# A change to a kernel

A Trainium2 kernel in raw Bass. Each change is traced through the code before it is run; then its result is given, and at the end why.

## The inputs

From the reference program:

~~~python
kernel_name = 'mk_decoder_postln_d1_seqx_r8_2e30d5'
~~~

The reference program's inputs, by name, type and shape:

~~~text
x: float32 [16, 128, 128]
ctx_1024: float32 [16, 77, 128]
L0_attn_norm_w: float32 [128]
L0_attn_in_proj_w: float32 [772, 128]
L0_attn_conv_w: float32 [512, 4]
L0_attn_conv_b: float32 [512]
L0_attn_A_log: float32 [4]
L0_attn_Dp: float32 [4]
L0_attn_dt_bias: float32 [4]
L0_attn_out_norm_w: float32 [256]
L0_attn_out_proj_w: float32 [128, 256]
L0_xattn_Wq_c: float32 [128, 128]
L0_xattn_bq_c: float32 [128]
L0_xattn_Wk_s: float32 [128, 128]
L0_xattn_bk_s: float32 [128]
L0_xattn_Wv_s: float32 [128, 128]
L0_xattn_bv_s: float32 [128]
L0_xattn_Wq_s: float32 [128, 128]
L0_xattn_bq_s: float32 [128]
L0_xattn_Wk_c: float32 [128, 128]
L0_xattn_bk_c: float32 [128]
L0_xattn_Wv_c: float32 [128, 128]
L0_xattn_bv_c: float32 [128]
L0_xattn_Wg: float32 [128, 256]
L0_xattn_bg: float32 [128]
L0_ffn_gate_W: float32 [128, 8]
L0_ffn_W1: float32 [8, 128, 64]
L0_ffn_b1: float32 [8, 64]
L0_ffn_W2: float32 [8, 64, 128]
L0_ffn_b2: float32 [8, 128]
L0_ffn_Ws1: float32 [128, 64]
L0_ffn_bs1: float32 [64]
L0_ffn_Ws2: float32 [64, 128]
L0_ffn_bs2: float32 [128]
L0_ffn_route_scale: float32 []
~~~

## The kernel

This version passes the check below. Parts that the changes do not touch are left out, as marked.

~~~python
import numpy as np
import concourse.bass as bass
from concourse import mybir
from contextlib import ExitStack
FP32 = mybir.dt.float32
BF16 = mybir.dt.bfloat16
ALU = mybir.AluOpType
ACT = mybir.ActivationFunctionType
AXIS = mybir.AxisListType
NB, L, D = 16, 128, 128
LS = 77
GB = 2
NG = NB // GB
T = GB * L
TS = GB * LS
DI, NH, HD = 256, 4, 64
# ... lines 17 to 21 left out
MAGIC = 12582912.0
FB = 4
NF = NB // FB
FT = FB * L
INV_SQRT_D = float(1.0 / np.sqrt(np.float32(D)))
# ... lines 27 to 32 left out
_ROWS = [("norm_w", D), ("out_norm_w", DI), ("Dp", NH), ("A_log", NH), ("dt_bias", NH),
         ("bg", 128), ("bv_s", 128), ("bv_c", 128), ("bs2", D), ("route_scale", 1)]
_CONSTS = [("ident", 128), ("upto", 128), ("after", 128), ("interp", 128), ("sel", (NE + 1) * 128), ("prio", E)]
# ... lines 36 to 44 left out
class Steps:
    def __init__(self, eng, sem):
        self.eng, self.sem, self.n = eng, sem, 0
    def mark(self, ins):
        ins.then_inc(self.sem, 1)
        self.n += 1
        return self.n
    def wait(self, count):
        self.eng.wait_ge(self.sem, count)
    def link(self, ins):
        self.wait(self.mark(ins))
def build(nc, x, ctxT, wpack, rpack, cpack, out):
    ctx = ExitStack()
    with ctx:
        def sb(name, shape, dt=FP32):
            return ctx.enter_context(nc.sbuf_tensor(name, shape, dt))
        def sem(name):
            return ctx.enter_context(nc.semaphore(name))
        def reach(eng, s, n):
            if n > 0:
                eng.wait_ge(s, n)
# ... lines 66 to 71 left out
        def r(name, rows=128):
            a, b = ROW[name]
            return R[0:rows, a:b]
        def c_(name, rows=128):
            a, b = CST[name]
            return C[0:rows, a:b]
        ident, upto, after = c_("ident"), c_("upto"), c_("after")
# ... lines 79 to 85 stand in the diff
        win_q = sb("win_q", [128, 772], BF16)
        wout_q = sb("wout_q", [128, 2, 128], BF16)
        low = sb("low", [128, 772])
        wsum = sb("wsum", [128, 2])
        wscale = sb("wscale", [128, 4])
        eps5_quarter = sb("eps5_quarter", [128, GB])
        a_exp = sb("a_exp", [128, NH])
# ... lines 93 to 101 left out
        x_all = sb("x_all", [128, NB, D])
        x_tok = sb("x_tok", [128, NB, DI])
        z_tok = sb("z_tok", [128, NB, DI])
        g_all = sb("g_all", [128, NB, L])
# ... lines 106 to 108 left out
        x1 = sb("x1", [128, NB, D])
        x2T = sb("x2T", [128, NB * L])
        x2b = x_all
        logit = sb("logit", [128, NB, E])
        u = sb("u", [128, GB, D])
        uc = sb("uc", [128, GB, D])
        junk = sb("junk", [128, GB, D])
        stats = sb("stats", [128, GB, 6])
        ms_x = sb("ms_x", [128, GB])
# ... lines 118 to 127 stand in the diff
        xs = sb("xs", [128, NC, GB, TAPS - 1 + L])
        acc = sb("acc", [128, NC, GB, L])
        xbc = sb("xbc", [128, NC, GB, L])
        dt_raw = sb("dt_raw", [128, GB, NH])
        v_dt = sb("v_dt", [128, GB * NH])
        na_dt = sb("na_dt", [128, GB * NH])
        e_dt = sb("e_dt", [128, GB * NH])
        l_dt = sb("l_dt", [128, GB * NH])
        seg = sb("seg", [128, GB, NH, L])
        ex = sb("ex", [128, GB, NH, L])
        u_dt = sb("u_dt", [128, GB, DI])
        y = sb("y", [128, GB, DI])
        junk_y = sb("junk_y", [128, GB, DI])
# ... lines 141 to 152 stand in the diff
        x_d = sb("x_d", [128, GB, DI])
        res1 = sb("res1", [128, GB, D])
        stats1 = sb("stats1", [128, GB, 6])
        mv1 = sb("mv1", [128, GB, 2])
        rstd1 = sb("rstd1", [128, GB])
        x1_s = sb("x1_s", [128, GB, D])
        x1T = sb("x1T", [128, GB, L])
# ... lines 160 to 176 left out
        e1T = sb("e1T", [KR, GB, L])
        e2 = sb("e2", [LS, GB, L])
        ipn = sb("ipn", [LS, GB, L])
        w2i = sb("w2i", [128, GB, L])
        eg = sb("eg", [128, GB, D])
        gt = sb("gt", [128, GB, D])
        s2c = sb("s2c", [128, GB, D])
        s2c_x1 = sb("s2c_x1", [128, GB, D])
        dif = sb("dif", [128, GB, D])
        res2 = sb("res2", [128, GB, D])
# ... lines 187 to 189 left out
        x2_s = sb("x2_s", [128, GB, D])
        x2T_s = sb("x2T_s", [128, GB, L])
# ... lines 192 to 197 left out
        gT = sb("gT", [3 * E, NB * L], BF16)
# ... lines 199 to 207 left out
        bank = [ctx.enter_context(nc.psum_tensor(f"bank{i}", [128, 512], FP32)) for i in range(8)]
        x0_in = sem("x0_in")
        x_in = sem("x_in")
        w_in = sem("w_in")
        w2_in = sem("w2_in")
        r_in = sem("r_in")
        c_in = sem("c_in")
        c2_in = sem("c2_in")
        act_steps = sem("act_steps")
        dve_steps = sem("dve_steps")
        pool_steps = sem("pool_steps")
        consts_ready = sem("consts_ready")
        ident_ready = sem("ident_ready")
        magic_ready = sem("magic_ready")
        wsum_ready = sem("wsum_ready")
        wsum_psum = sem("wsum_psum")
        win_ready = sem("win_ready")
        aexp_ready = sem("aexp_ready")
        bcol_ready = sem("bcol_ready")
        a_psum = sem("a_psum")
        attw_ready = sem("attw_ready")
        sel_ready = sem("sel_ready")
        score_ready = sem("score_ready")
        gt_att_ready = sem("gt_att_ready")
        res3_ready = sem("res3_ready")
        tap0_pool = sem("tap0_pool")
        xd_ready = sem("xd_ready")
# ... lines 235 to 251 stand in the diff
         eg_ready, rs_ready, dif_part, res2_ready, var2_ready, rstd2_ready, x2_ready, x2b_ready, x2t_psum,
         x2t_ready, logit_psum, logit_ready) = (sem(n) for n in (
            "p_psum vvs_psum p_ready vvs_ready vvc_psum vvc_ready s1_psum s2_psum nmx1_ready nmx2_ready "
            "e1_ready e2_ready e1n_ready ipn_ready e1t_psum w2i_psum e1t_ready w2i_ready o_psum s2c_ready "
            "eg_ready rs_ready dif_part res2_ready var2_ready rstd2_ready x2_ready x2b_ready x2t_psum "
            "x2t_ready logit_psum logit_ready").split())
        (gt_psum, gt_ready, h_psum, gb_psum, hid_ready, hs_ready, hg_ready, moe_psum, var3_ready, rstd3_ready,
         yout_ready) = (sem(n) for n in (
# ... lines 260 to 269 left out
        def main_loop(eng, steps, blocks, before=None, last_extras=()):
# ... lines 271 to 303 left out
            for g in range(NG):
                load_context(g)
            for g in range(NF):
                reach(sp, yout_ready, g + 1)
                sp.dma_start(out[bass.ds(g * FB, FB)].rearrange("b l d -> l b d"), y_out).then_inc(out_done, 16)
            reach(sp, out_done, 16 * NF)
# ... lines 310 to 333 stand in the diff
            def scaled_input(g):
# ... lines 335 to 346 stand in the diff
                reach(pool, y_psum, g)
                reach(pool, xtok_ready, g + 1)
                for j in range(GB):
                    pool.tensor_tensor(seg[:, j], upto.unsqueeze(1).to_broadcast([128, NH, L]),
                                       a_dt[:, batch(g, j), :].rearrange("p a h -> p (a h)").unsqueeze(2)
                                       .to_broadcast([128, NH, L]), ALU.mult).then_inc(seg_ready, 1)
# ... lines 353 to 361 left out
                reach(pool, xs_ready, 2 * g + 1)
                pool.tensor_scalar(acc[:, 1, :, :], xs[:, 1, :, TAPS - 1:],
                                   w("conv_w")[:, 2 * TAPS - 1:2 * TAPS], w("conv_b")[:, 1:2],
                                   ALU.mult, ALU.add).then_inc(tap0_pool, 1)
            def scaled_y(g):
                reach(pool, y_ready, g + 1)
# ... lines 368 to 378 stand in the diff
            def attention_residual(g):
                reach(pool, s2c_ready, GB * (g + 1))
                reach(pool, x1_ready, g + 1)
                reach(pool, res2_ready, g)
                pool.tensor_tensor(s2c_x1[:, :, :], s2c[:, :, :], x1[:, group(g), :], ALU.add).then_inc(rs_ready, 1)
            def second_rstd(g):
                reach(pool, var2_ready, g + 1)
                rstd(mv2, rstd2, neg_half[:, :], eps5, rstd2_ready)
            def expert_residual(g):
                reach(pool, x2_ready, g + 1)
                pool.tensor_tensor(x2b[:, group(g), :], x2_s[:, :, :],
                                   r("bs2").unsqueeze(1).to_broadcast([128, GB, D]), ALU.add).then_inc(x2b_ready, 1)
            pool.wait_ge(r_in, 16)
            pool.wait_ge(c_in, 16)
            pool.wait_ge(x0_in, 16)
            pool.wait_ge(w_in, 16)
            def later_inputs():
# ... lines 396 to 402 stand in the diff
                reach(pool, yout_ready, g)
                steps.link(pool.tensor_scalar(nm3[:, :], mv3[:, :, 0], -1.0, None, ALU.mult))
                steps.link(pool.tensor_tensor(rstd3[:, :], mv3[:, :, 1], eps5[:, :], ALU.add))
                steps.link(pool.tensor_tensor(rstd3[:, :], rstd3[:, :], neg_half4[:, :], ALU.pow))
                pool.tensor_tensor(nm3[:, :], nm3[:, :], rstd3[:, :], ALU.mult).then_inc(rstd3_ready, 1)
        @block.scalar
        def _(act):
            steps = Steps(act, act_steps)
            act.dma_start(R[:, :], rpack.rearrange("(a n) -> a n", a=1).to_broadcast([128, NROW])).then_inc(r_in, 16)
            act.dma_start(C[:, 0:C_FIRST], cpack[:, 0:C_FIRST]).then_inc(c_in, 16)
            act.dma_start(C[:, C_FIRST:NCST], cpack[:, C_FIRST:NCST]).then_inc(c2_in, 16)
            act.wait_ge(c_in, 16)
            act.activation(ident_bf[:, :], ident, ACT.Copy).then_inc(ident_ready, 1)
# ... lines 416 to 429 stand in the diff
            def evacuate_q(g):
                reach(act, q_psum, g + 1)
# ... lines 432 to 438 stand in the diff
                    reach(act, xs_ready, 2 * g + c // 2 + 1)
                    act.activation(acc[:, c, :, :], xs[:, c, :, TAPS - 1:], ACT.Identity,
                                   bias=w("conv_b")[:, c:c + 1],
                                   scale=w("conv_w")[:, c * TAPS + TAPS - 1:c * TAPS + TAPS]).then_inc(tap0_ready, 1)
            def gates(g):
                reach(act, v_ready, g)
                for j in range(GB):
                    reach(act, zd_psum, GB * g + j + 1)
                    act.activation(z_tok[:, batch(g, j), :], bank[j][:, 0:DI], ACT.Silu, scale=s_x[:, j:j + 1])
                    act.activation(dt_raw[:, j, :], bank[j][:, DI:DI + NH], ACT.Identity,
                                   scale=s_x[:, j:j + 1]).then_inc(zd_ready, 1)
# ... lines 450 to 456 left out
            def evacuate_x(g):
                reach(act, xt_psum, g + 1)
                act.activation(x_tok[:, group(g), :], bank[1][:, :].rearrange("p (b c) -> p b c", b=GB),
                               ACT.Copy).then_inc(xtok_ready, 1)
            def softplus_log(g):
                reach(act, v_ready, g + 1)
                reach(act, dt_ready, g)
                steps.link(act.activation(e_dt[:, :], na_dt[:, :], ACT.Exp))
                act.activation(l_dt[:, :], e_dt[:, :], ACT.Ln, bias=ones[:, 0:1]).then_inc(l_ready, 1)
            def silus(g):
                act.preload_act_table(ACT.Silu)
                gates(g)
                silu_xbc(g)
                act.preload_act_table_set("natural_log_exp_and_others")
            def decays(g):
                reach(act, y_psum, g)
                for j in range(GB):
# ... lines 474 to 480 stand in the diff
                    act.activation(junk_y[:, j, :], y[:, j, :], ACT.Square, scale=float(DI ** -0.5),
# ... lines 482 to 488 stand in the diff
            def y_evacuate(g):
# ... lines 490 to 496 stand in the diff
                reach(act, s2_psum, g)
                act.activation(x1T[:, :, :].rearrange("p b l -> p (b l)"), bank[4][:, 0:T], ACT.Copy).then_inc(x1t_ready, 1)
            def context_keys(g):
                reach(act, p_psum, g + 1)
                reach(act, s2_psum, g)
                act.activation(p1[:, :], bank[5][:, 0:TS], ACT.Identity, bias=vec[:, 0:1], scale=INV_SQRT_D)
                act.activation(p2[:, :], bank[5][:, TS:2 * TS], ACT.Identity, bias=vec[:, 1:2],
                               scale=INV_SQRT_D).then_inc(p_ready, 1)
            def context_values(g):
                reach(act, vvs_psum, g + 1)
                reach(act, o_psum, GB * g)
                act.activation(vvs[0:LS, :, 0:256], bank[6][0:LS, :].rearrange("p (b c) -> p b c", b=GB),
                               ACT.Copy).then_inc(vvs_ready, 1)
            def first_exps(g):
                reach(act, nmx1_ready, g + 1)
                reach(act, e1n_ready, g)
                for j in range(GB):
                    act.activation(e1[:, j, :], bank[7][:, j * LS:(j + 1) * LS], ACT.Exp, bias=nmx1[:, j:j + 1],
                                   accum_out=den1[:, j:j + 1]).then_inc(e1_ready, 1)
            def second_exps(g):
# ... lines 517 to 519 left out
                for j in range(GB):
                    act.activation(e2[:, j, :], bank[5][0:LS, j * L:(j + 1) * L], ACT.Exp, bias=nmx2[:, j:j + 1],
                                   accum_out=den2[:, j:j + 1]).then_inc(e2_ready, 1)
            def token_values(g):
                reach(act, vvc_psum, g + 1)
                reach(act, o_psum, GB * g)
                act.activation(vvc[:, :, :].rearrange("p b c -> p (b c)"), bank[6][:, :], ACT.Copy).then_inc(vvc_ready, 1)
            def evacuate_e1(g):
                reach(act, e1t_psum, g + 1)
                reach(act, o_psum, GB * g)
                act.activation(e1T[:, :, :].rearrange("p b l -> p (b l)"), bank[7][0:KR, 0:T], ACT.Copy).then_inc(e1t_ready, 1)
            def evacuate_w2(g):
                reach(act, w2i_psum, g + 1)
                reach(act, o_psum, GB * g)
                act.activation(w2i[:, :, :].rearrange("p b l -> p (b l)"), bank[5][:, 0:T], ACT.Copy).then_inc(w2i_ready, 1)
            def mixed(g):
# ... lines 536 to 538 left out
                for j in range(GB):
                    reach(act, o_psum, GB * g + j + 1)
                    at = steps.mark(act.activation(eg[:, j, :], bank[6 + j][:, 128:256], ACT.Exp, scale=-1.0))
                    act.activation(s2c[:, j, :], bank[6 + j][:, 256:384], ACT.Copy).then_inc(s2c_ready, 1)
                steps.wait(at)
                steps.link(act.activation(eg[:, :, :], eg[:, :, :], ACT.Ln, bias=ones[:, 0:1]))
                act.activation(gt[:, :, :], eg[:, :, :], ACT.Exp, scale=-1.0).then_inc(gt_att_ready, 1)
            def x2_evacuate(g):
                reach(act, x2t_psum, g + 1)
                reach(act, logit_psum, g)
                act.activation(x2T_s[:, :, :].rearrange("p b l -> p (b l)"), bank[5][:, 0:T], ACT.Copy).then_inc(x2t_ready, 1)
                act.activation(x2T[:, bass.ds(g * T, T)], bank[5][:, 0:T], ACT.Copy).then_inc(x2t_ready, 1)
# ... lines 551 to 558 left out
            def later_inputs():
                act.wait_ge(x_in, 16 * 3)
                act.wait_ge(c2_in, 16)
                act.activation(sel_bf[:, :], c_("sel", 3 * E), ACT.Copy).then_inc(sel_ready, 1)
# ... lines 563 to 571 left out
            def gates_to_rows(i):
                reach(act, gt_psum, i + 1)
                act.activation(gT[:, i * FT:(i + 1) * FT], bank[4 + i][0:3 * E, :], ACT.Copy).then_inc(gt_ready, 1)
            def hidden(g, t):
                reach(act, h_psum, NT * g + t + 1)
                act.activation(hid[:, t, :], bank[t % 2][:, :], ACT.Gelu, bias=w("b1")[:, t:t + 1]).then_inc(hid_ready, 1)
            def hidden_shared(g):
                reach(act, h_psum, NT * (g + 1))
                act.activation(hid_s[0:HID, :], bank[NE % 2][0:HID, :], ACT.Gelu, bias=w("bs1", HID)).then_inc(hs_ready, 1)
                reach(act, gb_psum, NT * (g + 1))
                act.activation(hid_s[HID:96, :], bank[2 + NE % 2][HID:96, :], ACT.Copy).then_inc(hs_ready, 1)
            def last_norm(g):
                reach(act, rstd3_ready, g + 1)
                reach(act, out_done, 16 * g)
                for j in range(FB):
                    ins = act.activation(y_out[:, j, :], res3[:, j, :], ACT.Identity, bias=nm3[:, j:j + 1],
# ... lines 588 to 608 left out
        def _(dve):
            steps = Steps(dve, dve_steps)
            dve.memset(magic_bias[:, :], MAGIC).then_inc(magic_ready, 1)
# ... lines 612 to 616 left out
            steps.link(dve.tensor_copy(wscale[:, 0:2], bank[7][:, 0:2]))
            steps.link(dve.tensor_scalar(wscale[:, 0:1], wscale[:, 0:1], 1.0 / (772 * D), 1e-5, ALU.mult, ALU.max))
            steps.link(dve.tensor_scalar(wscale[:, 1:2], wscale[:, 1:2], 1.0 / (DI * D), 1e-5, ALU.mult, ALU.max))
            steps.link(dve.tensor_scalar(wscale[:, 2:4], wscale[:, 0:2], -0.5, None, ALU.mult))
            steps.link(dve.tensor_scalar(wscale[:, 0:2], wscale[:, 0:2], 0.5, None, ALU.mult))
            steps.link(dve.tensor_scalar(low[:, :], win, wscale[:, 2:3], None, ALU.is_lt))
            steps.link(dve.scalar_tensor_tensor(win_q[:, :], win, wscale[:, 0:1], low[:, :], ALU.is_gt, ALU.subtract))
            steps.link(dve.tensor_scalar(low[:, 0:DI], wout, wscale[:, 3:4], None, ALU.is_lt))
            dve.scalar_tensor_tensor(wout_q[:, :, :].rearrange("p a b -> p (a b)"), wout, wscale[:, 1:2],
                                     low[:, 0:DI], ALU.is_gt, ALU.subtract).then_inc(win_ready, 1)
# ... lines 627 to 629 left out
            def attention_weights_start():
# ... lines 631 to 635 left out
                dve.tensor_scalar(bq_all[:, 0, :], ones[:, :], w("bq_c"), None, ALU.mult)
                dve.tensor_scalar(bq_all[:, 1, :], ones[:, :], w("bq_s"), None, ALU.mult).then_inc(bcol_ready, 1)
            def attention_weights_end():
# ... lines 639 to 645 left out
                steps.link(dve.tensor_scalar(vec[:, :], bank[7][:, 0:6], INV_SQRT_D, None, ALU.mult))
                dve.tensor_copy(cvec2[:, :], bank[7][:, 3:4])
                dve.tensor_scalar(cv1[:, :], ones[:, :], vec[:, 2:3], None, ALU.mult)
                for j in range(GB):
                    steps.link(dve.tensor_copy(vvs[BIAS:KR, j, :], bank[6][BIAS:KR, 0:384]))
                    ins = dve.tensor_tensor(vvs[BIAS:KR, j, 128:256], bank[6][BIAS:KR, 128:256], R[BIAS:KR, ROW["bg"][0]:ROW["bg"][1]],
                                            ALU.add)
                ins.then_inc(attw_ready, 1)
            def moments(src, stats_to, mv_to, n):
                for j in range(n):
                    at = steps.mark(dve.bn_stats(stats_to[:, j, :], src[:, j, :]))
                steps.wait(at)
                for j in range(n):
                    ins = dve.bn_aggr(mv_to[:, j, :], stats_to[:, j, :])
                return ins
            def centred(dst, src, mv_of):
                for j in range(GB):
                    at = steps.mark(dve.tensor_scalar(dst[:, j, :], src[:, j, :], mv_of[:, j, 0:1], None, ALU.subtract))
# ... lines 664 to 685 stand in the diff
                reach(dve, tap0_pool, g)
                reach(dve, conv_ready, NC * g)
                for i in range(2):
                    reach(dve, zx_psum, 2 * g + i + 1)
                    dve.tensor_tensor(xs[:, 2 * i:2 * i + 2, :, TAPS - 1:],
                                      bank[i][:, :].rearrange("p (c b l) -> p c b l", c=2, b=GB),
                                      s_row[:, :].rearrange("p (b l) -> p b l", b=GB).unsqueeze(1)
                                      .to_broadcast([128, 2, GB, L]), ALU.mult).then_inc(xs_ready, 1)
            def taps(g, tiles):
                done = [0] * NC
                for k in range(TAPS - 2, -1, -1):
                    for c in tiles:
# ... lines 698 to 703 left out
                        ins = dve.scalar_tensor_tensor(acc[:, c, :, :], xs[:, c, :, k:k + L],
# ... lines 705 to 714 left out
            def mask_g(g):
                reach(dve, g_psum, g + 1)
                dve.tensor_tensor(g_all[:, group(g), :], bank[0][:, 0:T].rearrange("p (b l) -> p b l", b=GB),
                                  upto.unsqueeze(1).to_broadcast([128, GB, L]), ALU.mult).then_inc(g_ready, 1)
            def softplus_start(g):
                reach(dve, dt_ready, g)
                reach(dve, zd_ready, GB * (g + 1))
                reach(dve, l_ready, g)
                steps.link(dve.tensor_tensor(v_dt[:, :].rearrange("p (b h) -> p b h", h=NH), dt_raw[:, :, :],
                                             r("dt_bias").unsqueeze(1).to_broadcast([128, GB, NH]), ALU.add))
                dve.scalar_tensor_tensor(na_dt[:, :], v_dt[:, :], -1.0, v_dt[:, :], ALU.mult, ALU.min).then_inc(v_ready, 1)
            def softplus_end(g):
                reach(dve, l_ready, g + 1)
                steps.link(dve.scalar_tensor_tensor(dt_sp[:, group(g), :].rearrange("p b h -> p (b h)"), v_dt[:, :], 0.0,
# ... lines 729 to 732 left out
            def decay_gram(g):
                reach(dve, g_ready, g + 1)
                for j in range(GB):
                    reach(dve, ex_ready, GB * g + j + 1)
                    dve.tensor_tensor(ex[:, j], ex[:, j], g_all[:, batch(g, j), :].to_broadcast([128, NH, L]),
                                      ALU.mult).then_inc(m_ready, 1)
            def gate_y(g):
                reach(dve, y_psum, g + 1)
                reach(dve, yw_ready, g)
                reach(dve, msy_ready, GB * g)
                dve.tensor_tensor(y[:, :, :], bank[3][:, :].rearrange("p (b c) -> p b c", b=GB),
# ... lines 744 to 761 stand in the diff
                                                             s_y_half[:, j:j + 1],
                                                             x_all[:, batch(g, j), :].rearrange("p a d -> p (a d)"),
                                                             ALU.mult, ALU.add))
                steps.wait(at)
                moments(res1, stats1, mv1, GB).then_inc(var1_ready, 1)
            def first_norm(g):
                reach(dve, rstd1_ready, g + 1)
                reach(dve, x1t_psum, g)
                for j in range(GB):
                    ins = dve.tensor_scalar(x1_s[:, j, :], res1[:, j, :], mv1[:, j, 0:1], rstd1[:, j:j + 1],
                                            ALU.subtract, ALU.mult)
# ... lines 773 to 776 left out
            def first_max(g):
                reach(dve, s1_psum, g + 1)
                reach(dve, e1_ready, GB * g)
                steps.link(dve.tensor_reduce(nmx1[:, :], bank[7][:, 0:TS].rearrange("p (b k) -> p b k", b=GB), AXIS.X,
                                             ALU.max, negate=True))
                dve.tensor_scalar(nmx1[:, :], nmx1[:, :], vec[:, 4:5], vec[:, 4:5], ALU.subtract,
                                  ALU.add).then_inc(nmx1_ready, 1)
            def second_max(g):
                reach(dve, s2_psum, g + 1)
                reach(dve, e2_ready, GB * g)
                dve.tensor_scalar(shift2[:, :], bank[5][0:LS, T:T + GB], INV_SQRT_D, vec[0:LS, 5:6], ALU.mult, ALU.add)
                steps.link(dve.tensor_reduce(mx2[:, :], bank[5][0:LS, 0:T].rearrange("p (b k) -> p b k", b=GB), AXIS.X,
                                             ALU.max))
                steps.link(dve.tensor_tensor(mx2[:, :], mx2[:, :], shift2[:, :], ALU.add))
                dve.tensor_tensor(nmx2[:, :], shift2[:, :], mx2[:, :], ALU.subtract).then_inc(nmx2_ready, 1)
            def first_weights(g):
                reach(dve, e1_ready, GB * (g + 1))
                reach(dve, e1t_psum, g)
                steps.link(dve.reciprocal(rden1[:, :], den1[:, :]))
                dve.tensor_tensor(e1n[:, :, 0:LS], e1[:, :, :], rden1[:, :].unsqueeze(2).to_broadcast([128, GB, LS]),
                                  ALU.mult).then_inc(e1n_ready, 1)
            def second_weights(g):
                reach(dve, e2_ready, GB * (g + 1))
                reach(dve, w2i_psum, g)
                steps.link(dve.reciprocal(rden2[:, :], den2[:, :]))
# ... lines 802 to 804 left out
            def difference(g):
                reach(dve, res2_ready, g)
                for j in range(GB):
                    reach(dve, s2c_ready, GB * g + j + 1)
                    dve.tensor_tensor(dif[:, j, :], bank[6 + j][:, 0:D], s2c[:, j, :], ALU.subtract).then_inc(dif_part, 1)
            def blend(g):
                reach(dve, dif_part, GB * (g + 1))
                reach(dve, gt_att_ready, g + 1)
                steps.link(dve.tensor_tensor(dif[:, :, :], dif[:, :, :], gt[:, :, :], ALU.mult))
# ... lines 814 to 816 left out
            def second_moments(g):
                reach(dve, res2_ready, g + 1)
                moments(res2, stats2, mv2, GB).then_inc(var2_ready, 1)
            def second_norm(g):
# ... lines 821 to 823 left out
                for j in range(GB):
                    ins = dve.tensor_scalar(x2_s[:, j, :], res2[:, j, :], mv2[:, j, 0:1], rstd2[:, j:j + 1],
                                            ALU.subtract, ALU.mult)
# ... lines 827 to 831 left out
            def router(i, b0, b1):
# ... lines 833 to 838 left out
                def do(ins_of):
                    return lambda: steps.link(ins_of())
# ... lines 841 to 846 left out
                def begin():
                    dve.wait_ge(score_ready, i + 1)
                    steps.link(dve.tensor_scalar(score, score, 1.0, None, ALU.add))
                return [
                    begin,
                    do(lambda: dve.reciprocal(score, score)),
# ... lines 853 to 858 left out
                    do(lambda: dve.reciprocal(largest2, largest1)),
# ... lines 860 to 862 left out
                    do(lambda: dve.tensor_tensor(rest, top, gates[:, :, 0:E], ALU.subtract)),
                    do(lambda: dve.tensor_copy(gates[:, :, E:2 * E], rest)),
                    do(lambda: dve.tensor_tensor(pick, rest, gates[:, :, E:2 * E], ALU.subtract)),
                    lambda: dve.tensor_copy(gates[:, :, 2 * E:3 * E], pick).then_inc(gate_ready, 1)]
            def dve_main_end():
                for piece in router(1, NB - FB, NB):
                    piece()
            dve.wait_ge(aexp_ready, 1)
            main_loop(dve, steps, [
# ... lines 872 to 878 stand in the diff
            dve_main_end()
            def gate_hidden(g):
                for t in range(NE):
                    reach(dve, hid_ready, NE * g + t + 1)
                    reach(dve, gb_psum, NT * g + t + 1)
                    dve.tensor_tensor(hid[:, t, :], hid[:, t, :], bank[2 + t % 2][:, :], ALU.mult).then_inc(hg_ready, 1)
            def residual(g):
                reach(dve, moe_psum, g + 1)
                reach(dve, yout_ready, g)
                for j in range(FB):
                    at = steps.mark(dve.tensor_tensor(res3[:, j:j + 1, :],
                                                      bank[4 + j][:, 0:D].rearrange("p (a d) -> p a d", a=1),
# ... lines 891 to 893 left out
                moments(res3, stats3, mv3, FB).then_inc(var3_ready, 1)
# ... lines 895 to 900 left out
        def _(pe):
            pe.wait_ge(consts_ready, N_CONSTS)
            pe.wait_ge(wsum_ready, 1)
            pe.matmul(bank[7][:, 0:2], ones[:, :], wsum[:, :], start=True, stop=True).then_inc(wsum_psum, 1)
            def attention_weights():
# ... lines 906 to 915 left out
                pe.matmul(bank[6][:, 0:128], bcol[:, 0, :], ident, start=True, stop=True)
                pe.matmul(bank[6][:, 256:384], bcol[:, 1, :], ident, start=True, stop=True)
                pe.matmul(bank[6][:, 128:256], bcol[:, 0, :], w("wgT")[:, 0:128], start=True, stop=False)
                pe.matmul(bank[6][:, 128:256], bcol[:, 1, :], w("wgT")[:, 128:256], start=False, stop=True).then_inc(a_psum, 1)
            def attention_weights_there():
                pe.wait_ge(attw_ready, 1)
            def keep_warm(g):
                for _ in range(2):
# ... lines 924 to 934 stand in the diff
                reach(pe, g_ready, g)
                reach(pe, xtok_ready, g)
                for c in range(NC):
                    ins = pe.matmul(bank[c // 2][:, c % 2 * T:(c % 2 + 1) * T], win_q[:, c * 128:(c + 1) * 128], qT[:, :],
                                    start=True, stop=True)
                    if c % 2:
                        ins.then_inc(zx_psum, 1)
            def project_gates(g):
                for j in range(GB):
                    reach(pe, xs_ready, 2 * g + j + 1)
                    pe.matmul(bank[j][:, 0:DI + NH], qT[:, j * L:(j + 1) * L], win_q[:, 512:772],
                              start=True, stop=True).then_inc(zd_psum, 1)
            def gram(g):
                reach(pe, zd_ready, GB * (g + 1))
                reach(pe, silu_ready, 2 * g + 1)
                for j in range(GB):
                    ins = pe.matmul(bank[0][:, j * L:(j + 1) * L], xbc[:, 2, j, :], xbc[:, 3, j, :], start=True, stop=True)
                ins.then_inc(g_psum, 1)
            def transpose_xc(g):
                reach(pe, zd_ready, GB * (g + 1))
                reach(pe, silu_ready, 2 * g + 2)
                for j in range(GB):
                    for c in range(2):
                        ins = pe.transpose(bank[1][:, j * DI + c * 128:j * DI + (c + 1) * 128], xbc[:, c, j, :], ident)
                ins.then_inc(xt_psum, 1)
            def log_decays(g):
                reach(pe, var1_ready, g)
# ... lines 962 to 966 left out
            def scan_out(g):
                for j in range(GB):
                    reach(pe, xd_ready, GB * g + j + 1)
                    reach(pe, m_ready, GB * g + j + 1)
                    pe.matmul(bank[3][:, j * DI:(j + 1) * DI], ident, x_d[:, j, :], start=True, stop=False)
                    reach(pe, udt_ready, GB * g + j + 1)
                    for h in range(NH):
                        o = bank[3][:, j * DI + h * HD:j * DI + (h + 1) * HD]
                        ins = pe.matmul(o, ex[:, j, h, :], u_dt[:, j, h * HD:(h + 1) * HD],
# ... lines 976 to 986 stand in the diff
                for j in range(GB):
                    for c in range(2):
                        ins = pe.matmul(bank[3][:, j * D:(j + 1) * D], y_qT[:, j, c, :], wout_q[:, c, :],
                                        start=c == 0, stop=c == 1)
                ins.then_inc(proj_psum, 1)
            def transpose_x1(g):
                reach(pe, x1s_ready, g + 1)
                for j in range(GB):
                    ins = pe.transpose(bank[4][:, j * L:(j + 1) * L], x1_s[:, j, :], ident)
# ... lines 996 to 1018 left out
            def second_scores(g):
                reach(pe, p_ready, g + 1)
                reach(pe, x1t_ready, g + 1)
                for j in range(GB):
                    pe.matmul(bank[5][0:LS, T + j:T + j + 1], ctx_s[:, j * LS:(j + 1) * LS], cvec2[:, :],
                              start=True, stop=True)
                for j in range(GB):
                    ins = pe.matmul(bank[5][0:LS, j * L:(j + 1) * L], p2[:, j * LS:(j + 1) * LS], x1T[:, j, :],
# ... lines 1027 to 1034 left out
            def transpose_e1(g):
                reach(pe, e1n_ready, g + 1)
                for j in range(GB):
                    ins = pe.transpose(bank[7][0:KR, j * L:(j + 1) * L], e1n[:, j, :], ident)
                ins.then_inc(e1t_psum, 1)
            def interpolate(g):
                reach(pe, ipn_ready, g + 1)
                for j in range(GB):
                    ins = pe.matmul(bank[5][:, j * L:(j + 1) * L], e2[:, j, :], ipn[:, j, :], start=True, stop=True)
# ... lines 1044 to 1052 left out
            def transpose_x2(g):
                reach(pe, x2_ready, g + 1)
                for j in range(GB):
                    ins = pe.transpose(bank[5][:, j * L:(j + 1) * L], x2_s[:, j, :], ident)
# ... lines 1057 to 1080 left out
            def gates_to_rows(i, part):
# ... lines 1082 to 1084 left out
                for j in range(FB):
                    ins = pe.matmul(bank[4 + i][0:3 * E, j * L:(j + 1) * L],
                                    gate3[:, i * FB + j, :], ident_bf[:, :], start=True, stop=True)
# ... lines 1088 to 1107 left out
            def down(g, t):
# ... lines 1109 to 1114 left out
                for j in range(FB):
                    lhs, rhs = ((hid[:, t, j * L:(j + 1) * L], w("w2")[:, t * D:(t + 1) * D]) if t < NE else
                                (hid_s[0:96, j * L:(j + 1) * L], w("w2s", 96)))
                    ins = pe.matmul(bank[4 + j][:, 0:D], lhs, rhs, start=t == 0, stop=t == NE)
# ... lines 1119 to 1139 left out
def kernel(**inputs):
# ... lines 1141 to 1157 left out
    parts = {
        "win": _np.concatenate([w_in[DI:DI + 512], w_in[:DI], w_in[DI + 512:]]).T,
        "wout": tiles(a["attn_out_proj_w"].T),
        "conv_w": tiles(a["attn_conv_w"]), "conv_b": tiles(a["attn_conv_b"][:, None]),
        "wq_c": a["xattn_Wq_c"], "wk_s": a["xattn_Wk_s"], "wq_s": a["xattn_Wq_s"], "wk_c": a["xattn_Wk_c"],
        "wv_s": a["xattn_Wv_s"], "wv_sT": a["xattn_Wv_s"].T, "wv_c": a["xattn_Wv_c"], "wv_cT": a["xattn_Wv_c"].T,
        "wgT": tiles(a["xattn_Wg"].T),
# ... lines 1165 to 1167 left out
        "gate_w": a["ffn_gate_W"], "w1": a["ffn_W1"].transpose(1, 0, 2).reshape(D, E * HID), "ws1": a["ffn_Ws1"],
        "b1": tiles(a["ffn_b1"].reshape(-1, 1)), "bs1": column(a["ffn_bs1"]),
        "w2": tiles(a["ffn_W2"].reshape(E * HID, D)), "w2s": w2s,
# ... lines 1171 to 1180 left out
    interp = _np.zeros((128, L), f32)
    pos = _np.clip((_np.arange(L, dtype=f32) + f32(0.5)) * f32(LS / L) - f32(0.5), f32(0.0), f32(LS - 1))
# ... lines 1183 to 1185 left out
    for l in range(L):
# ... lines 1187 to 1196 left out
    arrays = {"x": a["x"], "ctxT": a["ctx_1024"].transpose(2, 0, 1).reshape(D, NB * LS),
# ... lines 1198 to 1204 left out
    args.append(nc.dram_tensor("out", (NB, L, D), FP32, kind="ExternalOutput").ap())
# ... lines 1206 to 1208 left out
~~~

## The check

Each version is built for the chip and then run in the instruction-level simulator with its race detector on. The run must end, and the outputs must be finite and agree with the reference within bounds. A version can fail by a data race, a semaphore race, a deadlock, NaN or inf, wrong values, a read of memory that it has not written, or a refusal by the build. The simulator fills memory that was never written with NaN and refuses most reads of bytes that still belong to an earlier tile.

## Change 1, to the kernel above

~~~diff
--- before.py
+++ after.py
@@ -79,7 +79,7 @@
         ident_bf = sb("ident_bf", [128, 128], BF16)
         ones = sb("ones", [128, 128])
         neg_half = sb("neg_half", [128, GB])
-        neg_one = sb("neg_one", [128, GB])
+        neg_magic = sb("neg_magic", [128, 1])
         neg_half4 = sb("neg_half4", [128, FB])
         eps5 = sb("eps5", [128, FB])
         magic_bias = sb("magic_bias", [128, 1])
@@ -118,10 +118,13 @@
         mv_u = sb("mv_u", [128, GB, 2])
         amax_u = sb("amax_u", [128, GB])
         s_x = sb("s_x", [128, GB])
+        t_x = sb("t_x", [128, GB])
+        floor_x = sb("floor_x", [128, GB])
+        m_x = sb("m_x", [128, GB])
         f_x = sb("f_x", [128, GB])
-        pool_t = [sb(f"pool_t{i}", [128, GB]) for i in range(3)]
+        rms_x = [sb(f"rms_x{i}", [128, GB]) for i in range(2)]
+        rms_y = [sb(f"rms_y{i}", [128, GB]) for i in range(2)]
         qm = sb("qm", [128, GB, D])
-        q_bf = sb("q_bf", [128, GB, D], BF16)
         diag = sb("diag", [128, GB, 128])
         qT = sb("qT", [128, T], BF16)
         s_row = sb("s_row", [128, T])
@@ -141,12 +144,13 @@
         y_w = sb("y_w", [128, GB, DI])
         y_c = sb("y_c", [128, GB, DI])
         y_qm = sb("y_qm", [128, GB, DI])
-        y_q = sb("y_q", [128, GB, DI], BF16)
         y_qT = sb("y_qT", [128, GB, 2, L], BF16)
         ms_y = sb("ms_y", [128, GB])
         mv_y = sb("mv_y", [128, GB, 2])
         amax_y = sb("amax_y", [128, GB])
-        s_y = sb("s_y", [128, GB])
+        t_y = sb("t_y", [128, GB])
+        floor_y = sb("floor_y", [128, GB])
+        m_y = sb("m_y", [128, GB])
         f_y = sb("f_y", [128, GB])
         stats_y = sb("stats_y", [128, GB, 6])
         s_y_half = sb("s_y_half", [128, GB])
@@ -235,17 +239,23 @@
         gate_ready = sem("gate_ready")
         out_done = sem("out_done")
         ctx_in = sem("ctx_in")
-        (u_ready, ms_ready, amax_ready, fx_ready, qm_ready, q_ready, diag_ready, q_psum, qt_ready, zx_psum,
+        mvu_ready = sem("mvu_ready")
+        mvy_ready = sem("mvy_ready")
+        tx_ready = sem("tx_ready")
+        ty_ready = sem("ty_ready")
+        sx_ready = sem("sx_ready")
+        sy_ready = sem("sy_ready")
+        (u_ready, ms_ready, amax_ready, fx_ready, qm_ready, diag_ready, q_psum, qt_ready, zx_psum,
          xs_ready, tap0_ready, conv_ready, silu_ready, g_psum, xt_psum, g_ready, xtok_ready, zd_psum, zd_ready,
          v_ready, l_ready, dt_ready) = (sem(n) for n in (
-            "u_ready ms_ready amax_ready fx_ready qm_ready q_ready diag_ready q_psum qt_ready zx_psum "
+            "u_ready ms_ready amax_ready fx_ready qm_ready diag_ready q_psum qt_ready zx_psum "
             "xs_ready tap0_ready conv_ready silu_ready g_psum xt_psum g_ready xtok_ready zd_psum zd_ready "
             "v_ready l_ready dt_ready").split())
         (seg_ready, udt_ready, ss_psum, ex_ready, m_ready, y_psum, y_ready, msy_ready, yw_ready, amaxy_ready,
-         fy_ready, yqm_ready, yq_ready, yqt_psum, yqt_ready, proj_psum, var1_ready, rstd1_ready,
+         fy_ready, yqm_ready, yqt_psum, yqt_ready, proj_psum, var1_ready, rstd1_ready,
          x1s_ready, x1_ready, x1t_psum, x1t_ready) = (sem(n) for n in (
             "seg_ready udt_ready ss_psum ex_ready m_ready y_psum y_ready msy_ready yw_ready amaxy_ready "
-            "fy_ready yqm_ready yq_ready yqt_psum yqt_ready proj_psum var1_ready rstd1_ready "
+            "fy_ready yqm_ready yqt_psum yqt_ready proj_psum var1_ready rstd1_ready "
             "x1s_ready x1_ready x1t_psum x1t_ready").split())
         (p_psum, vvs_psum, p_ready, vvs_ready, vvc_psum, vvc_ready, s1_psum, s2_psum, nmx1_ready, nmx2_ready,
          e1_ready, e2_ready, e1n_ready, ipn_ready, e1t_psum, w2i_psum, e1t_ready, w2i_ready, o_psum, s2c_ready,
@@ -310,24 +320,20 @@
         @block.gpsimd
         def _(pool):
             steps = Steps(pool, pool_steps)
-            for what, value in ((ones[:, :], 1.0), (neg_half[:, :], -0.5), (neg_one[:, :], -1.0), (neg_half4[:, :], -0.5),
+            for what, value in ((ones[:, :], 1.0), (neg_half[:, :], -0.5), (neg_magic[:, :], -MAGIC), (neg_half4[:, :], -0.5),
                                 (eps5[:, :], 1e-5), (eps5_quarter[:, :], 0.25e-5), (xs[:, :, :, 0:TAPS - 1], 0.0), (vvs[:, :, :], 0.0),
                                 (e1n[:, :, :], 0.0), (bcol[:, :, :], 0.0)):
                 pool.memset(what, value).then_inc(consts_ready, 1)
             pool.wait_ge(consts_ready, N_CONSTS - 1)
             pool.memset(e1n[:, :, BIAS:KR], 1.0).then_inc(consts_ready, 1)
             pool.wait_ge(consts_ready, N_CONSTS)
-            def quant_scales(ms, mv, amax, s_to, f_to, ready, half_to=None):
-                a, b, t = (p[:, :] for p in pool_t)
+            def inverse_rms(ms, mv, scratch, t_to, floor_to, ready):
+                a, b = (p[:, :] for p in scratch)
                 steps.link(pool.tensor_scalar(a, ms[:, :], 1e-5, 1e-11, ALU.mult, ALU.add))
                 steps.link(pool.tensor_tensor(b, a, mv[:, :, 1], ALU.add))
-                steps.link(pool.tensor_tensor(t, b, neg_half[:, :], ALU.pow))
-                steps.link(pool.tensor_tensor(a, t, amax[:, :], ALU.mult))
-                steps.link(pool.tensor_scalar(s_to[:, :], a, 1e-5, 1.0 / 127.0, ALU.max, ALU.mult))
-                if half_to is not None:
-                    pool.tensor_scalar(half_to[:, :], s_to[:, :], 0.5, None, ALU.mult)
-                steps.link(pool.tensor_tensor(b, s_to[:, :], neg_one[:, :], ALU.pow))
-                pool.tensor_tensor(f_to[:, :], t, b, ALU.mult).then_inc(ready, 1)
+                steps.link(pool.tensor_tensor(t_to[:, :], b, neg_half[:, :], ALU.pow))
+                steps.link(pool.tensor_tensor(a, b, t_to[:, :], ALU.mult))
+                pool.tensor_scalar(floor_to[:, :], a, 1e-5 / 127.0, None, ALU.mult).then_inc(ready, 1)
             def rstd(var, dst, half, eps, ready):
                 steps.link(pool.tensor_tensor(dst[:, :], var[:, :, 1], eps[:, 0:half.shape[1]], ALU.add))
                 pool.tensor_tensor(dst[:, :], dst[:, :], half, ALU.pow).then_inc(ready, 1)
@@ -335,12 +341,12 @@
                 reach(pool, amax_ready, g)
                 pool.tensor_tensor(u[:, :, :], x_all[:, group(g), :],
                                    r("norm_w").unsqueeze(1).to_broadcast([128, GB, D]), ALU.mult).then_inc(u_ready, 1)
-            def input_scales(g):
+            def input_rms(g):
                 reach(pool, ms_ready, GB * (g + 1))
-                reach(pool, amax_ready, g + 1)
-                reach(pool, zd_ready, GB * g)
-                reach(pool, diag_ready, g)
-                quant_scales(ms_x, mv_u, amax_u, s_x, f_x, fx_ready)
+                reach(pool, mvu_ready, g + 1)
+                reach(pool, tx_ready, g)
+                reach(pool, sx_ready, g)
+                inverse_rms(ms_x, mv_u, rms_x, t_x, floor_x, tx_ready)
             def scan_inputs(g):
                 reach(pool, dt_ready, g + 1)
                 reach(pool, ss_psum, GB * g)
@@ -368,11 +374,12 @@
                 reach(pool, amaxy_ready, g)
                 pool.tensor_tensor(y_w[:, :, :], y[:, :, :], r("out_norm_w").unsqueeze(1).to_broadcast([128, GB, DI]),
                                    ALU.mult).then_inc(yw_ready, 1)
-            def y_scales(g):
+            def y_rms(g):
                 reach(pool, msy_ready, GB * (g + 1))
-                reach(pool, amaxy_ready, g + 1)
-                reach(pool, var1_ready, g)
-                quant_scales(ms_y, mv_y, amax_y, s_y, f_y, fy_ready, half_to=s_y_half)
+                reach(pool, mvy_ready, g + 1)
+                reach(pool, ty_ready, g)
+                reach(pool, sy_ready, g)
+                inverse_rms(ms_y, mv_y, rms_y, t_y, floor_y, ty_ready)
             def first_rstd(g):
                 reach(pool, var1_ready, g + 1)
                 rstd(mv1, rstd1, neg_half[:, :], eps5_quarter, rstd1_ready)
@@ -396,7 +403,7 @@
                 pool.wait_ge(x_in, 16 * 3)
             main_loop(pool, steps, [
                 (scaled_input, 3), (first_rstd, 0), (scan_inputs, 1), (first_tap, 2), (scaled_y, 1),
-                (attention_residual, 0), (y_scales, 1), (input_scales, 3), (second_rstd, 0), (expert_residual, 0)],
+                (attention_residual, 0), (y_rms, 1), (input_rms, 3), (second_rstd, 0), (expert_residual, 0)],
                 before={-2: later_inputs})
             for g in range(0, NF):
                 reach(pool, var3_ready, g + 1)
@@ -416,14 +423,14 @@
             act.wait_ge(r_in, 16)
             act.activation(a_exp[:, :], r("A_log"), ACT.Exp).then_inc(aexp_ready, 1)
             def mean_square(g):
-                reach(act, fx_ready, g)
+                reach(act, tx_ready, g)
                 reach(act, ms_ready, GB * g)
                 for j in range(GB):
                     act.activation(junk[:, j, :], x_all[:, batch(g, j), :], ACT.Square, scale=float(D ** -0.5),
                                    accum_out=ms_x[:, j:j + 1]).then_inc(ms_ready, 1)
             def quantise(g):
                 reach(act, fx_ready, g + 1)
-                reach(act, q_ready, g)
+                reach(act, q_psum, g)
                 for j in range(GB):
                     act.activation(qm[:, j, :], uc[:, j, :], ACT.Identity, bias=magic_bias[:, 0:1],
                                    scale=f_x[:, j:j + 1]).then_inc(qm_ready, 1)
@@ -432,7 +439,8 @@
                 reach(act, zd_psum, GB * g)
                 reach(act, xs_ready, 2 * g)
                 act.activation(s_row[:, :], bank[0][:, 0:T], ACT.Copy)
-                act.activation(qT[:, :], bank[0][:, T:T + T // 2].bitcast(BF16), ACT.Copy).then_inc(qt_ready, 1)
+                act.activation(qT[:, :], bank[0][:, T:2 * T], ACT.Identity,
+                               bias=neg_magic[:, 0:1]).then_inc(qt_ready, 1)
             def first_tap(g):
                 reach(act, silu_ready, 2 * g)
                 for c in (2, 3, 0):
@@ -474,7 +482,7 @@
                     reach(act, ss_psum, GB * g + j + 1)
                     act.activation(ex[:, j].rearrange("p h l -> p (h l)"), bank[3 + j][:, :], ACT.Exp).then_inc(ex_ready, 1)
             def y_square(g):
-                reach(act, fy_ready, g)
+                reach(act, ty_ready, g)
                 reach(act, msy_ready, GB * g)
                 reach(act, y_ready, g + 1)
                 for j in range(GB):
@@ -482,7 +490,7 @@
                                    accum_out=ms_y[:, j:j + 1]).then_inc(msy_ready, 1)
             def y_quantise(g):
                 reach(act, fy_ready, g + 1)
-                reach(act, yq_ready, g)
+                reach(act, yqt_psum, g)
                 for j in range(GB):
                     act.activation(y_qm[:, j, :], y_c[:, j, :], ACT.Identity, bias=magic_bias[:, 0:1],
                                    scale=f_y[:, j:j + 1]).then_inc(yqm_ready, 1)
@@ -490,7 +498,7 @@
                 reach(act, yqt_psum, g + 1)
                 reach(act, proj_psum, g)
                 act.activation(y_qT[:, :, :, :].rearrange("p b c l -> p (b c l)"),
-                               bank[4][:, 0:GB * DI // 2].bitcast(BF16), ACT.Copy).then_inc(yqt_ready, 1)
+                               bank[4][:, :], ACT.Identity, bias=neg_magic[:, 0:1]).then_inc(yqt_ready, 1)
             def x1_evacuate(g):
                 reach(act, x1t_psum, g + 1)
                 reach(act, vvc_psum, g)
@@ -664,22 +672,26 @@
                 steps.wait(at)
             def input_stats(g):
                 reach(dve, u_ready, g + 1)
-                reach(dve, fx_ready, g)
+                reach(dve, tx_ready, g)
                 reach(dve, qm_ready, GB * g)
-                steps.link(moments(u, stats, mv_u, GB))
+                moments(u, stats, mv_u, GB).then_inc(mvu_ready, 1)
+                reach(dve, mvu_ready, g + 1)
                 centred(uc, u, mv_u)
                 dve.tensor_reduce(amax_u[:, :], uc[:, :, :], AXIS.X, ALU.max,
                                   apply_absolute_value=True).then_inc(amax_ready, 1)
+            def input_scale(g):
+                reach(dve, amax_ready, g + 1)
+                reach(dve, tx_ready, g + 1)
+                reach(dve, zd_ready, GB * g)
+                steps.link(dve.scalar_tensor_tensor(m_x[:, :], amax_u[:, :], 1.0 / 127.0, floor_x[:, :], ALU.mult, ALU.max))
+                dve.reciprocal(f_x[:, :], m_x[:, :]).then_inc(fx_ready, 1)
+                dve.tensor_tensor(s_x[:, :], m_x[:, :], t_x[:, :], ALU.mult).then_inc(sx_ready, 1)
             def step_diagonal(g):
-                reach(dve, fx_ready, g + 1)
+                reach(dve, sx_ready, g + 1)
                 reach(dve, q_psum, g)
                 for j in range(GB):
                     ins = dve.tensor_scalar(diag[:, j, :], ident, s_x[:, j:j + 1], None, ALU.mult)
                 ins.then_inc(diag_ready, 1)
-            def round_q(g):
-                reach(dve, q_psum, g)
-                reach(dve, qm_ready, GB * (g + 1))
-                dve.tensor_scalar(q_bf[:, :, :], qm[:, :, :], MAGIC, None, ALU.subtract).then_inc(q_ready, 1)
             def conv(g):
                 reach(dve, qt_ready, g + 1)
                 reach(dve, tap0_ready, 3 * g)
@@ -744,18 +756,22 @@
                                   z_tok[:, group(g), :], ALU.mult).then_inc(y_ready, 1)
             def y_stats(g):
                 reach(dve, yw_ready, g + 1)
-                reach(dve, fy_ready, g)
+                reach(dve, ty_ready, g)
                 reach(dve, yqm_ready, GB * g)
-                steps.link(moments(y_w, stats_y, mv_y, GB))
+                moments(y_w, stats_y, mv_y, GB).then_inc(mvy_ready, 1)
+                reach(dve, mvy_ready, g + 1)
                 centred(y_c, y_w, mv_y)
                 dve.tensor_reduce(amax_y[:, :], y_c[:, :, :], AXIS.X, ALU.max,
                                   apply_absolute_value=True).then_inc(amaxy_ready, 1)
-            def y_round(g):
-                reach(dve, yqm_ready, GB * (g + 1))
-                reach(dve, yqt_psum, g)
-                dve.tensor_scalar(y_q[:, :, :], y_qm[:, :, :], MAGIC, None, ALU.subtract).then_inc(yq_ready, 1)
+            def y_scale(g):
+                reach(dve, amaxy_ready, g + 1)
+                reach(dve, ty_ready, g + 1)
+                steps.link(dve.scalar_tensor_tensor(m_y[:, :], amax_y[:, :], 1.0 / 127.0, floor_y[:, :], ALU.mult, ALU.max))
+                dve.reciprocal(f_y[:, :], m_y[:, :]).then_inc(fy_ready, 1)
+                dve.scalar_tensor_tensor(s_y_half[:, :], m_y[:, :], 0.5, t_y[:, :], ALU.mult, ALU.mult).then_inc(sy_ready, 1)
             def first_residual(g):
                 reach(dve, proj_psum, g + 1)
+                reach(dve, sy_ready, g + 1)
                 reach(dve, x1s_ready, g)
                 for j in range(GB):
                     at = steps.mark(dve.scalar_tensor_tensor(res1[:, j, :], bank[3][:, j * D:(j + 1) * D],
@@ -872,7 +888,7 @@
                 (first_norm, 0), (input_stats, 3), (conv, 2), (second_max, 0), (decay_gram, 1), (first_max, 0),
                 (keep_x1, 0), (second_weights, 0), (first_weights, 0), (gate_y, 1), (taps_bc, 2), (y_stats, 1),
                 (difference, 0), (taps_x, 2), (blend, 0), (second_moments, 0), (mask_g, 2), (softplus_start, 2),
-                (y_round, 1), (step_diagonal, 3), (round_q, 3), (second_norm, 0), (first_residual, 1),
+                (y_scale, 1), (input_scale, 3), (step_diagonal, 3), (second_norm, 0), (first_residual, 1),
                 (router_logits, 0), (softplus_end, 2)],
                 before={-2: attention_weights_start, -1: attention_weights_end},
                 last_extras=router(0, 0, NB - FB))
@@ -924,11 +940,11 @@
                     pe.matmul(bank[2][:, :], ident_bf[:, :], win_q[:, 0:512], start=True, stop=True)
             def transpose_q(g):
                 reach(pe, diag_ready, g + 1)
-                reach(pe, q_ready, g + 1)
+                reach(pe, qm_ready, GB * (g + 1))
                 reach(pe, g_ready, g)
                 pe.matmul(bank[0][:, 0:T], ones[:, :], diag[:, :, :].rearrange("p b l -> p (b l)"), start=True, stop=True)
                 for j in range(GB):
-                    ins = pe.transpose(bank[0][:, T + j * 64:T + (j + 1) * 64].bitcast(BF16), q_bf[:, j, :], ident_bf[:, :])
+                    ins = pe.transpose(bank[0][:, T + j * L:T + (j + 1) * L], qm[:, j, :], ident)
                 ins.then_inc(q_psum, 1)
             def project(g):
                 reach(pe, qt_ready, g + 1)
@@ -976,11 +992,11 @@
                                         start=False, stop=h == NH - 1)
                 ins.then_inc(y_psum, 1)
             def transpose_y(g):
-                reach(pe, yq_ready, g + 1)
+                reach(pe, yqm_ready, GB * (g + 1))
                 for j in range(GB):
                     for c in range(2):
-                        ins = pe.transpose(bank[4][:, (2 * j + c) * 64:(2 * j + c + 1) * 64].bitcast(BF16),
-                                           y_q[:, j, c * 128:(c + 1) * 128], ident_bf[:, :])
+                        ins = pe.transpose(bank[4][:, (2 * j + c) * L:(2 * j + c + 1) * L],
+                                           y_qm[:, j, c * 128:(c + 1) * 128], ident)
                 ins.then_inc(yqt_psum, 1)
             def project_out(g):
                 reach(pe, yqt_ready, g + 1)
~~~

### Trace

1. The diff, in order.
- `neg_one` becomes `neg_magic` [128,1].
- `t_x`, `floor_x`, `m_x` and `rms_x` replace `pool_t`; `q_bf` goes.
- `t_y`, `floor_y`, `m_y` and `rms_y` arrive; `y_q` and `s_y` go.
- Six semaphores are added; `q_ready` and `yq_ready` are removed.
- Pool: the memset list changes, and `quant_scales` becomes `inverse_rms`, used by `input_rms` and `y_rms`.
- ACT: four waits change; `evacuate_q` reads bank 0 columns 256 to 511, and `y_evacuate` reads all of bank 4.
- DVE: `input_scale` and `y_scale` are added, the two rounding blocks go, and `first_residual` waits on `sy_ready`.
- PE: fp32 transposes of `qm` and `y_qm` with `ident`.

2. Constants and space. The memset list still has ten entries plus the later `e1n` one, so the `N_CONSTS` total is unchanged. ACT first reads `neg_magic` after `q_psum` >= 1, and PE passed `pe.wait_ge(consts_ready, N_CONSTS)` before that increment. SBUF shrinks: `q_bf` (512 B) and `y_q` (1024 B) leave, and only a few 8-byte columns arrive. Semaphores grow by four net.

3. Arithmetic. Let b = var + 1e-5*ms + 1e-11 and t = b^-0.5. Before: s = max(t*amax, 1e-5)/127 and f = t/s. Now floor = b*t*1e-5/127 and m = max(amax/127, floor), so f = 1/m. Then m*t = max(amax*t, b*t*t*1e-5)/127, and b*t*t = 1, so s agrees. `s_y_half` = m*0.5*t also agrees. The difference is fp32 rounding.

4. Does the transposed value keep its integer? `qm` holds 12582912 + q, exact in fp32. The transpose has fp32 operands and output, and changes nothing in the value. The Trainium skill (ScalarE: Activation LUTs) gives scale and bias as one fused multiply-add in fp32, so `bias=neg_magic[:, 0:1]` yields exactly q. With |q| about 127 at most, bf16 holds it. The values survive.

5. Shapes. `transpose_q` writes columns 256 to 383 for j=0 and 384 to 511 for j=1; `evacuate_q` reads 256 to 511 into `qT` [128,256]. `transpose_y` writes slots (2j+c)*128 = 0, 128, 256, 384, and the flattened `y_qT` order b, c, l is the same. Each output sits in one bank. fp32 input meets fp32 `ident` and an fp32 output.

6. Is `ident` loaded when PE uses it for g=0? ACT executes `act.wait_ge(c_in, 16)` before any `quantise`, and PE waits `qm_ready` >= 2. That chain orders the DMA before the PE read.

7. Input path, WAR. For g=0 all back waits are zero. For g=1:
- `qm` is rewritten after `q_psum` >= 1, which the last transpose of g=0 raises.
- `f_x` is rewritten after `input_stats(1)` waited `qm_ready` >= 2, so both g=0 quantise reads are over.
- `t_x` and `floor_x` are rewritten after `sx_ready` >= 1. The linked `m_x` instruction read `floor_x` earlier.
- `mv_u` waits `tx_ready` >= 1 for the pool reader; `centred` drains its own reads.
- `ms_x` waits `tx_ready` >= 1.
The middle trip g=4 and the last, g=7, use 4 and 7 (or 8 and 14) in the same way.

8. Is `s_x` overwritten while `step_diagonal(g-1)` still reads it, now that the `diag_ready` wait is gone from the scale computation? `input_scale(g)` waits `zd_ready` >= 2g. Those gates follow `project_gates(g-1)`, which follows `qt_ready`, `q_psum` and PE's wait `diag_ready` >= g. The diagonal reads are complete by then, and the gate reads on ACT are covered directly.

9. Same-engine RAW. The Trainium skill (VectorE: DVE Perf Modes) warns that DVE's drain does not make read-after-write safe. `m_x` and `m_y` use `steps.link`; `mv_u` is followed by `reach(dve, mvu_ready, g + 1)`, and `mv_y` likewise; `amax_u` waits `amax_ready` >= g+1; `s_x` waits `sx_ready` in `step_diagonal`; `s_y_half` waits `sy_ready` in `first_residual`. On Pool, a, b and t are linked. The final read of `a` raises `tx_ready`, awaited before the next reuse. Separate `rms_x` and `rms_y` keep the two calls from sharing scratch.

10. Y path, WAR. `y_qm` waits `yqt_psum` >= g. `f_y` is protected by `y_stats` waiting `yqm_ready` >= 2g. `t_y` and `floor_y` wait `sy_ready` >= g. `s_y_half` was read by `first_residual(g-1)`, whose marks were waited. `ms_y` and `mv_y` wait `ty_ready` >= g.

11. Bank 4 is a shared bank: `transpose_y(g)` now waits ACT's `yqm_ready` rather than DVE's `yq_ready`. Could `x1_evacuate(g-1)` still read it? In iteration g-1 DVE runs `second_max(g-1)`, whose `s2_psum` >= g requires PE to have passed `x1t_ready` >= g. `y_scale(g)` comes later on DVE and raises `fy_ready`, then ACT raises `yqm_ready`. The order survives because `y_scale` occupies `y_round`'s place. The `decays(g)` reads precede `y_psum`, hence `gate_y`. Bank 0 is guarded by `g_ready` >= g, after the previous gates and gram were evacuated.

12. Deadlock. `quantise(i+3)` now needs DVE `input_scale(i+3)`, after `mask_g(i+2)`. The old `fx_ready` already needed `zd_ready` for `gates(i+2)`, so ACT placed `silus(i+2)` first. `difference` and `blend` need `mixed(i)`; Pool's `attention_residual(i)` before `y_scales(i+1)` already forced that before `y_quantise(i+1)`. The remaining question is whether ACT runs `y_quantise(i+1)` before `silus(i+2)`: DVE would then stand at `mask_g(i+2)` or `softplus_start(i+2)` and never reach `y_scale(i+1)`. The ACT block list is left out, so nothing printed establishes that cycle.

13. New Pool waits: `y_rms(i+1)` needs `mvy_ready`, raised in `y_stats(i+1)`; `input_rms(i+3)` needs `mvu_ready`, raised early in the iteration, and `sx_ready` >= i+3 from the previous one. Neither waits on a later DVE block of its own iteration. Each new semaphore has one incrementing engine, so no semaphore mixing appears.

14. Weighing: the riskiest new access is the full-width bank 4 transpose, closed by the chain from `reach(dve, s2_psum, g + 1)` through `fy_ready` and `yqm_ready`. The unseen ACT order leaves a residual hang risk at `y_quantise`, but no fault follows from the printed lines. The forecast is a pass.

Verdict before the run: it passes the check (chance of passing: 80 in 100).

### Result

The version passed the check.

## Why change 1 passed

A near version failed with a data race:

~~~text
RaceCondition: Single-core race (core 0)
WRITE(pool_t0) without proper synchronization with prior op READ(pool_t0) which is Pool instruction #43, but this WRITE is only synchronized with Pool instructions through #42.
Prior Instruction I-169 :  PL TensorScalarPtr wait:S[pool_steps]>=12 out=[dt.float32@floor_y_set:[[2, 128], [1, 2]]] in=[dt.float32@pool_t0_set:[[2, 128], [1, 2]], 0.00000007874015748031497] op0=AluOpType.mult reverse0=False op1=AluOpType.bypass reverse1=False apply_transpose=False is_tensor_scalar_addr=False is_scalar_tensor_tensor=False is_tensor_tensor_scan=False negate_second_output=False  update:S[ty_ready]++1
[cut]
~~~

From that version to this one:

~~~diff
--- before.py
+++ after.py
@@ -123,5 +123,6 @@
         m_x = sb("m_x", [128, GB])
         f_x = sb("f_x", [128, GB])
-        pool_t = [sb(f"pool_t{i}", [128, GB]) for i in range(2)]
+        rms_x = [sb(f"rms_x{i}", [128, GB]) for i in range(2)]
+        rms_y = [sb(f"rms_y{i}", [128, GB]) for i in range(2)]
         qm = sb("qm", [128, GB, D])
         diag = sb("diag", [128, GB, 128])
@@ -327,6 +328,6 @@
             pool.memset(e1n[:, :, BIAS:KR], 1.0).then_inc(consts_ready, 1)
             pool.wait_ge(consts_ready, N_CONSTS)
-            def inverse_rms(ms, mv, t_to, floor_to, ready):
-                a, b = (p[:, :] for p in pool_t)
+            def inverse_rms(ms, mv, scratch, t_to, floor_to, ready):
+                a, b = (p[:, :] for p in scratch)
                 steps.link(pool.tensor_scalar(a, ms[:, :], 1e-5, 1e-11, ALU.mult, ALU.add))
                 steps.link(pool.tensor_tensor(b, a, mv[:, :, 1], ALU.add))
@@ -344,6 +345,7 @@
                 reach(pool, ms_ready, GB * (g + 1))
                 reach(pool, mvu_ready, g + 1)
-                reach(pool, fx_ready, g)
-                inverse_rms(ms_x, mv_u, t_x, floor_x, tx_ready)
+                reach(pool, tx_ready, g)
+                reach(pool, sx_ready, g)
+                inverse_rms(ms_x, mv_u, rms_x, t_x, floor_x, tx_ready)
             def scan_inputs(g):
                 reach(pool, dt_ready, g + 1)
@@ -376,6 +378,7 @@
                 reach(pool, msy_ready, GB * (g + 1))
                 reach(pool, mvy_ready, g + 1)
-                reach(pool, fy_ready, g)
-                inverse_rms(ms_y, mv_y, t_y, floor_y, ty_ready)
+                reach(pool, ty_ready, g)
+                reach(pool, sy_ready, g)
+                inverse_rms(ms_y, mv_y, rms_y, t_y, floor_y, ty_ready)
             def first_rstd(g):
                 reach(pool, var1_ready, g + 1)
~~~

The likeliest place to break was the scratch in `inverse_rms`. Its last instruction reads `a` and raises only `ready`, which `steps.link` does not await. In the near version both calls shared `pool_t`. `y_rms(0)` ends with the printed read of `pool_t0` into `floor_y`, at `S[pool_steps]>=12`. That count fits `input_rms(0)`, `input_rms(1)` and `y_rms(0)` at four links each, if no left-out Pool block links earlier. The next writer is then likely `input_rms(2)`. Its waits named `ms_ready`, `mvu_ready` and `fx_ready`, none of which covers `ty_ready`.

Here `rms_x` and `rms_y` are separate, so a call only meets its own path's previous read. `reach(pool, tx_ready, g)` and `reach(pool, ty_ready, g)` close that one. `reach(pool, sx_ready, g)` and `reach(pool, sy_ready, g)` cover the DVE reads of `t_x` and `t_y`, which stand in the instruction after the one that raises `fx_ready` or `fy_ready`.

The deciding rule comes from the message: a later Pool write needs a wait or an explicit drain that covers an earlier Pool read of the same bytes. The Trainium skill (GPSIMD Engine Reference) names the hazard for partitions another core wrote. Both operands here start alike, so each core meets only its own share; on a chip the near version's race is likely harmless, not run.

The trace in hindsight. The forecast was right. Step 9 decided it: "Separate `rms_x` and `rms_y` keep the two calls from sharing scratch", together with the awaited `tx_ready`. Step 12 rested on the left-out ACT block list, and step 14 kept a hang risk at `y_quantise` from it; the result settles that this order does not deadlock in the simulator. Step 7 did not follow reuse of `m_x`, which `reach(dve, sx_ready, g + 1)` in `step_diagonal` closes.

To carry over. When a helper is called for two pipelines on one Pool queue and both share its scratch buffers, check that a wait or an explicit drain orders the next call, from either pipeline, after the helper's last scratch read.
